# Transformer decoder: attention blocks, mixture of experts and windowed local layers

A Trainium2 kernel in raw Bass, and a series of changes to it. Each change is traced through the code, then its result is given.

The kernel keeps `X` in SBUF and takes it through attention blocks, a mixture of experts and six local layers, with one instruction stream per engine and counting semaphores between them. In the D core each of 32 steps `u` has PE put scores in `PQ[:, u % 2, :]`, DVE subtract the maximum into `PD4`, ACT apply `Exp`, PE transpose into `PR`, ACT copy to `PTD4`, and PE multiply with `VD4` into `PS`, which DVE normalises into `OD3`. For every four steps PE transposes `OD3` through `PR`, ACT copies it to `OTD3`, PE applies `WDO` into `PQ` bank 2 or 3, and DVE adds the result to `X`. Every eight steps `d_project` refills those same two banks with projections, which ACT and DVE evacuate. In the local layers `f_project` multiplies projections in `PQ` by the tables in `TABF` on DVE, and GPSIMD adds the two products.

## The inputs

The reference program's inputs, by name, type and shape:

~~~text
x: float32 [4, 256, 128]
ctx_1024: float32 [4, 1601, 128]
L0_attn_Wq: float32 [128, 128]
L0_attn_bq: float32 [128]
L0_attn_Wk: float32 [128, 128]
L0_attn_bk: float32 [128]
L0_attn_Wv: float32 [128, 128]
L0_attn_bv: float32 [128]
L0_attn_rel_emb: float32 [16, 511]
L0_xattn_hW: float32 [128, 128]
L0_xattn_hb: float32 [128]
L0_xattn_cW: float32 [128, 128]
L0_xattn_cb: float32 [128]
L0_xattn_qW: float32 [128, 128]
L0_xattn_qb: float32 [128]
L0_xattn_kW: float32 [128, 128]
L0_xattn_kb: float32 [128]
L0_xattn_vW: float32 [128, 128]
L0_xattn_vb: float32 [128]
L0_xattn_oW: float32 [128, 128]
L0_xattn_ob: float32 [128]
L0_ffn_centroids: float32 [8, 128]
L0_ffn_ln_g: float32 [8, 128]
L0_ffn_ln_b: float32 [8, 128]
L0_ffn_W1: float32 [8, 128, 512]
L0_ffn_b1: float32 [8, 512]
L0_ffn_W2: float32 [8, 512, 128]
L0_ffn_b2: float32 [8, 128]
L1_attn_w_qkv: float32 [3072, 128]
L1_attn_w_out: float32 [128, 1024]
L1_attn_ln_w: float32 [128]
L1_attn_ln_b: float32 [128]
L1_xattn_Wq: float32 [128, 128]
L1_xattn_Wk: float32 [128, 128]
L1_xattn_Wv: float32 [128, 128]
L1_xattn_Wo: float32 [128, 128]
L1_ffn_Wqkv: float32 [6, 128, 3072]
L1_ffn_q_scale: float32 [6, 64]
L1_ffn_k_scale: float32 [6, 64]
L1_ffn_Wo: float32 [6, 1024, 128]
L1_ffn_ln_g: float32 [6, 128]
L1_ffn_ln_b: float32 [6, 128]
L1_ffn_W1: float32 [6, 128, 682]
L1_ffn_b1: float32 [6, 682]
L1_ffn_W2: float32 [6, 341, 128]
L1_ffn_b2: float32 [6, 128]
~~~

## The kernel

This version passes the check below. Parts that the changes do not touch are left out, as marked.

~~~python
from contextlib import ExitStack
import concourse.bass as bass
from concourse import mybir
F32 = mybir.dt.float32
BF16 = mybir.dt.bfloat16
ACT = mybir.ActivationFunctionType
ALU = mybir.AluOpType
AXX = mybir.AxisListType.X
P = 128
T = 1024
HC = 512
NB = 4
SEQ = 256
EPS = 1e-5
BIG = 3.0e38
AH, ADK = 16, 8
SK = 1601
KT = (SK + P - 1) // P
KLAST = SK - (KT - 1) * P
XSCALE = 1.0 / float(P) ** 0.5
NE, FF = 8, 512
FT = FF // P
NH, DH = 16, 64
CH = NH * DH // P
DEPTH, WIN = 6, 32
GI = 341
GT = 3
QK_SCALE = 8.0
SEGF = P + WIN
V_BQ, V_BK, V_BV, V_HB, V_QB, V_KB, V_CB, V_VB, V_OB, V_LW, V_LB = range(11)
V_EG, V_EB, V_EB2, V_EB1 = 11, 19, 27, 35
NVEC = V_EB1 + NE * FT
L_G, L_B, L_B2, L_B1A, L_B1G = 0, 1, 2, 3, 6
NLV = 9
C_ID, C_MEAN, C_BLK, C_HM, C_PR, C_MD, C_MF, C_ROT = 0, 128, 256, 384, 400, 432, 560, 880
NCST = C_ROT + 4 * 2 * DH
def ln_steps(name, exact):
    return [f"{name}.{s}" for s in ["mean", "xc", "sq", "var", "rs"] + ["rc"] * exact + ["out"]]
def pairs(name, what):
    return [f"{name}.{w}{e}" for w in what for e in ("", "e")]
CHAIN = (ln_steps("A", True) + pairs("A", "qkv") + [f"A.{w}{j}" for j in range(2) for w in ("rc", "on", "ot", "res")]
# ... lines 42 to 48 left out
AT = {n: i for i, n in enumerate(CHAIN)}
LAYER = (["shift", "v", "core", "wo", "woe", "shift2"] + ln_steps("f", False) + ["aff", "ffn", "w2", "w2e"])
LAT = {n: i for i, n in enumerate(LAYER)}
def decoder(nc, xT, cst, vec, wa, rel, ctxT, ctxN, wb, cen, we1, we2, wd, we, lvec, wfq, scl, wfo, wf1, wf2, out):
    with ExitStack() as ctx:
        def sb(name, cols, dt=F32):
            return ctx.enter_context(nc.sbuf_tensor(name, [P, cols], dt))
        def sem(name):
            return ctx.enter_context(nc.semaphore(name))
        X, XC, SQ, RS, XN, XI = (sb(n, T) for n in ("X", "XC", "SQ", "RS", "XN", "XI"))
        CST = sb("CST", NCST)
        VEC = sb("VEC", NVEC)
        LV = sb("LV", NLV)
        LV6 = sb("LV6", DEPTH * NLV)
        IDB = sb("IDB", P, BF16)
        MDB = sb("MDB", P, BF16)
        MFB = sb("MFB", 2 * SEGF, BF16)
        small = sb("small", 256)
        W_A = sb("W_A", 3 * P)
        W_B = sb("W_B", 7 * P)
        W_E = sb("W_E", 4 * P)
        CEN = sb("CEN", NE)
        MOE = sb("MOE", 2 * NE * FF)
        REL = sb("REL", AH * 3 * P)
        WORK = sb("WORK", 13060 + 11600)
# ... lines 74 to 78 left out
        def carve(at, cols):
            return WORK[:, at:at + cols], at + cols
# ... lines 81 to 97 left out
        QA, KA, VA = XI[:, :], SQ[:, :], RS[:, :]
        VA3 = VA.rearrange("p (t d) -> p t d", d=P)
        ON_A = XC[:, 0:512].rearrange("p (n q m) -> p n q m", n=2, q=2)
# ... lines 101 to 122 left out
        OH = OHW.bitcast(BF16).rearrange("p (e t) -> p e t", e=NE)
        assert a <= 13060 + 11600
        OHT = small[:, 192:224].bitcast(BF16).rearrange("p (h a e) -> p h a e", h=2, e=NE)
        WDQ = REL[:, 0:3 * NH * DH]
        WDO = REL[:, 3 * NH * DH:3 * NH * DH + CH * P].rearrange("p (c d) -> p c d", c=CH)
# ... lines 128 to 155 left out
        OTF = REL[:, 0:CH * HC].rearrange("p (c t) -> p c t", c=CH)
        ONF = REL[:, CH * HC:CH * HC + 2 * 2 * P].rearrange("p (n q m) -> p n q m", n=2, q=2)
# ... lines 158 to 166 left out
        TABF = XN[:, 0:512].rearrange("p (n q d) -> p n q d", n=4, q=2)
        NSQ, NRM, NRC = (XN[:, 512 + 128 * z:640 + 128 * z].rearrange("p (w n h) -> p w n h", w=2, n=4) for z in range(3))
        WFQ = MOE[:, 0:3072]
        WFO = MOE[:, 5120:6144].rearrange("p (c d) -> p c d", c=CH)
# ... lines 171 to 173 left out
        PS = [ctx.enter_context(nc.psum_tensor(f"ps{i}", [P, 512], F32)) for i in range(2)]
        PQ = ctx.enter_context(nc.psum_tensor("pq", [P, 4, 512], F32))
        PR = [ctx.enter_context(nc.psum_tensor(f"pr{i}", [P, 512], F32)) for i in range(2)]
# ... lines 177 to 181 left out
        x_s, x_mx, x_nb1, x_nb2, x_e, x_t, x_pta, x_ptd, x_o, x_rc, x_on, x_ot, x_at = (
            sem(f"x_{n}") for n in "s mx nb1 nb2 e t pta ptd o rc on ot at".split())
        c_xe, c_h, c_r, c_y, c_ye, c_acc = (sem(f"c_{n}") for n in "xe h r y ye acc".split())
        d_p, d_va, d_vd, d_s, d_mx, d_sub, d_e, d_t, d_pt, d_o, d_rc, d_on, d_wo, d_res, d_one = (
            sem(f"d_{n}") for n in "p va vd s mx sub e t pt o rc on wo res one".split())
        f_lv, f_tab, f_qp, f_sq, f_red, f_nrm, f_gd, f_rc1, f_t2, f_t1, f_add, f_km, f_v, f_va, f_vd, f_qt, f_ke = (
            sem(f"f_{n}") for n in "lv tab qp sq red nrm gd rc1 t2 t1 add km v va vd qt ke".split())
        f_s, f_mx, f_sub, f_e, f_t, f_pt, f_o, f_rc, f_on, f_g, f_a, f_ge, f_hh = (
            sem(f"f_{n}") for n in "s mx sub e t pt o rc on g a ge hh".split())
        ld_lv, ld_fq, ld_fo, ld_f1 = (sem(f"ld_{n}") for n in "lv fq fo f1".split())
        stored = sem("stored")
        d_jobs = []
        for u in range(32 + 4):
            d_jobs += [("p", u - 1)] * (1 <= u <= 32) + [("o", u // 4 - 1, g) for g in range(2) if u >= 6 and u % 4 == 2 + g]
        d_job = {j: n for n, j in enumerate(d_jobs)}
        f_jobs = []
        for u in range(32 + 4):
            f_jobs += [("p", u - 2)] * (2 <= u <= 33) + [("o", (u - 4) // 2)] * (u >= 5 and u % 2 == 1)
        f_job = {j: n for n, j in enumerate(f_jobs)}
        block = ctx.enter_context(nc.Block())
        HALVES = range(2)
        def cols(h):
            return slice(h * HC, (h + 1) * HC)
        def at(t, h):
            return t[:, cols(h)] if t.shape[1] == T else t[:, :]
        def turn(eng, h, name):
            if AT[name]:
                eng.wait_ge(half[h], AT[name])
        def ln_pe(pe, name, src, halves=HALVES, turn=turn):
            for h in halves:
                turn(pe, h, f"{name}.mean")
                nc.tensor.matmul(PS[h][:, :], mean_w, at(src, h), start=True, stop=True).then_inc(half[h], 1)
            for h in halves:
                turn(pe, h, f"{name}.var")
                nc.tensor.matmul(PS[h][:, :], mean_w, SQ[:, cols(h)], start=True, stop=True).then_inc(half[h], 1)
        def ln_act(act, name, exact, halves=HALVES, turn=turn):
            for h in halves:
                turn(act, h, f"{name}.sq")
                nc.scalar.activation(SQ[:, cols(h)], XC[:, cols(h)], ACT.Square).then_inc(half[h], 1)
            for h in halves:
                turn(act, h, f"{name}.rs")
                nc.scalar.activation(RS[:, cols(h)], PS[h][:, :], ACT.Sqrt if exact else ACT.Abs_reciprocal_sqrt,
                                     bias=eps_ap).then_inc(half[h], 1)
        def ln_dve(dve, name, src, dst, exact, halves=HALVES, turn=turn):
            for h in halves:
                turn(dve, h, f"{name}.xc")
                nc.vector.tensor_tensor(XC[:, cols(h)], at(src, h), PS[h][:, :], ALU.subtract).then_inc(half[h], 1)
            for h in halves:
                if exact:
                    turn(dve, h, f"{name}.rc")
                    nc.vector.reciprocal(RS[:, cols(h)], RS[:, cols(h)]).then_inc(half[h], 1)
            for h in halves:
                turn(dve, h, f"{name}.out")
                nc.vector.tensor_tensor(at(dst, h), XC[:, cols(h)], RS[:, cols(h)], ALU.mult).then_inc(half[h], 1)
        eps_ap = small[:, 255:256]
        def proj_pe(pe, name, w, src):
            for h in HALVES:
                turn(pe, h, name)
                nc.tensor.matmul(PS[h][:, :], w, src[:, cols(h)], start=True, stop=True).then_inc(half[h], 1)
        def bias_act(act, name, dst, col):
            for h in HALVES:
                turn(act, h, name)
                if col is None:
                    ins = nc.scalar.activation(dst[:, cols(h)], PS[h][:, :], ACT.Copy)
                else:
                    ins = nc.scalar.activation(dst[:, cols(h)], PS[h][:, :], ACT.Identity, bias=VEC[:, col:col + 1])
                ins.then_inc(half[h], 1)
        def add_dve(dve, name, dst, col, other):
            for h in HALVES:
                turn(dve, h, name)
                if col is None:
                    ins = nc.vector.tensor_tensor(dst[:, cols(h)], PS[h][:, :], other[:, cols(h)], ALU.add)
                else:
                    ins = nc.vector.scalar_tensor_tensor(dst[:, cols(h)], PS[h][:, :], VEC[:, col:col + 1],
                                                         other[:, cols(h)], ALU.add, ALU.add)
                ins.then_inc(half[h], 1)
        def x_pe(pe, k, W):
# ... lines 259 to 274 left out
                def transposed(g):
                    if g == 1:
                        if n:
                            pe.wait_ge(x_ptd, n)
                    elif 3 * n + g:
                        pe.wait_ge(x_pta, (3 * n, 0, 3 * n + 1, 3 * n + 2)[g])
                    for j in range(4 * g, min(4 * g + 4, KT)):
                        rows = P if j < KT - 1 else KLAST
                        last = nc.tensor.transpose(PR[g % 2][0:rows, (j % 4) * P:(j % 4 + 1) * P],
                                                   PX3[:, t % 2, j * P:j * P + rows], ident)
                    last.then_inc(x_t, 1)
# ... lines 286 to 305 left out
            def turn_over(t):
                pe.wait_ge(x_on, 8 * k + t + 1)
                nc.tensor.transpose(PS[t // 4][:, P:2 * P], ONX3[:, t % 2, :], ident).then_inc(x_ot, 1)
            for t in range(8):
                scores(t)
# ... lines 311 to 317 left out
        def x_act(act, k):
            def take(u):
                act.wait_ge(x_ot, 8 * k + u + 1)
                nc.scalar.activation(XA[:, u * P:(u + 1) * P], PS[u // 4][:, P:2 * P], ACT.Copy).then_inc(x_at, 1)
            for t in range(9):
                if t >= 2:
                    take(t - 2)
                if t:
                    n = 8 * k + t - 1
                    for g in range(3):
# ... lines 328 to 330 left out
                        nc.scalar.activation(PTX4[:, (t - 1) % 2, 4 * g:4 * g + 4, :],
                                             PR[g % 2][:, :].rearrange("p (j q) -> p j q", q=P), ACT.Copy).then_inc(x_pta, 1)
                if t < 8:
                    n = 8 * k + t
# ... lines 335 to 341 left out
        def x_dve(dve, k):
            for t in range(9):
                if t < 8:
# ... lines 345 to 352 left out
                    nc.vector.tensor_scalar(small[:, 16 + t:17 + t], small[:, 8 + t:9 + t], small[:, 40 + t:41 + t],
                                            XSCALE, ALU.add, ALU.mult).then_inc(x_nb2, 1)
                if t:
                    n, u = 8 * k + t - 1, t - 1
                    dve.wait_ge(x_t, 4 * n + 4)
                    if n >= 2:
                        dve.wait_ge(x_o, n - 1)
                    nc.vector.tensor_copy(PTX4[0:KLAST, u % 2, 12, :], PR[1][0:KLAST, 0:P]).then_inc(x_ptd, 1)
                    dve.wait_ge(x_e, n + 1)
                    nc.vector.reciprocal(small[:, 32 + u:33 + u], small[:, 24 + u:25 + u]).then_inc(x_rc, 1)
# ... lines 363 to 368 left out
        def PFS(n):
            return PF3[:, n, :].rearrange("p (q k) -> p q k", q=2)[:, :, 0:SEGF]
        F_BASE = len(CHAIN)
        F_END = F_BASE + DEPTH * len(LAYER)
        def fturn(eng, p, layer, name):
            eng.wait_ge(half[p], layer * len(LAYER) + (F_BASE + LAT[name]))
        SLOTS = 4 * CH // 2 + 8
        TAIL = ["wo", "woe", "shift2", "f.mean", "f.xc", "f.sq", "f.var", "f.rs", "f.out", "aff", "ffn0", "ffn1", "ffn2", "w2", "w2e"]
        def local_layers(eng, project, core, tail):
            project(0, 0, lambda slot: None)
            def tail_of(p, layer):
                return lambda slot: tail(TAIL[slot], p, layer) if slot < len(TAIL) else None
# ... lines 381 to 429 left out
        def _(pool):
            pool.wait_ge(ld_c, 16)
            for b in range(NB):
# ... lines 433 to 436 left out
                nc.gpsimd.tensor_tensor(KM4[:, b % 2, :, :],
                                        KA[:, b * SEQ:(b + 1) * SEQ].unsqueeze(1).to_broadcast([P, AH, SEQ]),
                                        head_mask.unsqueeze(2).to_broadcast([P, AH, SEQ]), ALU.mult).then_inc(a_km, 1)
            def f_project(p, layer, between):
                base = layer * 32 + 16 * p
                def add(v):
                    w, n, c = v // 8, v % 8 // 2, v % 2 * 512
                    dst = (KN3, QN3)[w][:, n, c:c + 512]
                    pool.wait_ge(f_t1, base + (v + 1))
                    nc.gpsimd.tensor_tensor(dst, dst, T2F3[:, v % 2, :], ALU.add).then_inc(f_add, 1)
                def normalise(n):
                    k = KN3[:, n, :].rearrange("p (h k) -> p h k", k=DH)
                    pool.wait_ge(f_rc1, layer * 4 + (2 * p + 1))
                    pool.wait_ge(f_add, base + 8)
                    nc.gpsimd.tensor_tensor(k, k, NRC[:, 0, n, :].unsqueeze(2).to_broadcast([P, NH, DH]), ALU.mult).then_inc(f_km, 1)
                for v in range(2 * 8):
                    add(v)
# ... lines 454 to 459 left out
        def _(pe):
# ... lines 461 to 472 left out
            def a_scores(u):
                b, hp, q = u // 16, u // 2 % 8, u % 2
                if u % 16 == 0:
                    pe.wait_ge(half[b // 2], AT["A.ve"] + 1)
                    pe.wait_ge(a_km, b + 1)
                if u >= 2:
                    pe.wait_ge(a_ns, u - 1)
                nc.tensor.matmul(PQ[:, u % 2, :], QA[:, (2 * b + q) * P:(2 * b + q + 1) * P],
                                 KM4[:, b % 2, 2 * hp:2 * hp + 2, :], start=True, stop=True).then_inc(a_s, 1)
            def a_transpose(u):
                pe.wait_ge(a_e, u + 1)
                if u >= 2:
                    pe.wait_ge(a_pt, u - 1)
                for i in range(2):
                    for k in range(2):
                        last = nc.tensor.transpose(PR[u % 2][:, (2 * i + k) * P:(2 * i + k + 1) * P],
                                                   PA4[:, u % 2, i, k * P:(k + 1) * P], ident)
                last.then_inc(a_t, 1)
# ... lines 491 to 502 left out
            def a_out(b):
                turn(pe, b // 2, f"A.ot{b % 2}")
                for q in range(2):
                    last = nc.tensor.transpose(PS[b // 2][:, q * P:(q + 1) * P], ON_A[:, b % 2, q, :], ident)
                last.then_inc(half[b // 2], 1)
# ... lines 508 to 553 left out
            def w2(u):
                e = u // 2
                pe.wait_ge(c_r, 4 * u + 4)
                if u >= 2:
                    pe.wait_ge(c_ye, u - 1)
                for j in range(FT):
                    last = nc.tensor.matmul(PR[u % 2][:, :], W2M[:, e, j, :], HM4[:, u % 2, j, :], start=(j == 0), stop=(j == FT - 1))
                last.then_inc(c_y, 1)
# ... lines 562 to 569 left out
                    w2(u - 1)
            w2(2 * NE - 1)
            ln_pe(pe, "D", X)
            ln_pe(pe, "D2", XN)
            pe.wait_ge(ld_d, 16)
            def d_project(g):
                if g == 0:
                    for h in HALVES:
                        turn(pe, h, "E.mean")
                for w in range(12):
                    n = 12 * g + w
                    bank = PQ[:, 2 + n % 2, :]
                    if w == 0 and g >= 2:
                        pe.wait_ge(d_res, 2 * g - 2)
                    if n >= 2:
                        pe.wait_ge(d_va if n % 2 == 0 else d_vd, n // 2)
                    if w < 8:
                        for k in range(2):
                            c = 2 * (w // 2) + k + (w % 2) * CH
                            last = nc.tensor.matmul(bank[:, k * 256:(k + 1) * 256], WDQ[:, c * P:(c + 1) * P],
                                                    XD[:, 256 * g:256 * (g + 1)], start=True, stop=True)
                    else:
                        b0 = 256 * g + P * ((w - 8) // 2)
                        last = nc.tensor.matmul(bank, XD[:, b0:b0 + P],
                                                WDQ[:, 2 * NH * DH + 512 * (w % 2):2 * NH * DH + 512 * (w % 2) + 512],
                                                start=True, stop=True)
                    last.then_inc(d_p, 1)
            for u in range(32 + 5):
                if u < 32:
                    g, n, q = u // 8, u // 4, u % 4
                    if u % 8 == 0:
                        d_project(g)
                        pe.wait_ge(d_va, 6 * (g + 1))
                        pe.wait_ge(d_vd, 6 * (g + 1))
                    if u >= 2:
                        pe.wait_ge(d_sub, u - 1)
                    nc.tensor.matmul(PQ[:, u % 2, :], IDB[:, :], MDB[:, :].unsqueeze(1).to_broadcast([P, 4, P]),
                                     start=True, stop=False)
                    for i in range(4):
                        r, c, b0 = 64 * (q % 2), 4 * (q // 2) + i, P * (n % 2)
# ... lines 610 to 612 left out
                if 0 <= u - 1 < 32:
                    v = u - 1
                    job = d_job["p", v]
                    pe.wait_ge(d_e, v + 1)
                    if job >= 2:
                        pe.wait_ge(d_pt, job - 1)
                    for i in range(4):
                        last = nc.tensor.transpose(PR[job % 2][:, i * P:(i + 1) * P], PD4[:, v % 2, i, :], ident)
                    last.then_inc(d_t, 1)
                if 0 <= u - 2 < 32:
                    v = u - 2
                    pe.wait_ge(d_pt, d_job["p", v] + 1)
                    if v >= 2:
                        pe.wait_ge(d_on, v - 1)
                    for i in range(4):
                        last = nc.tensor.matmul(PS[v % 2][:, i * (DH + 1):(i + 1) * (DH + 1)], PTD4[:, v % 2, i, :],
                                                VD4[:, v // 4 % 4, 2 * (4 * (v % 4 // 2) + i) + v % 2, :], start=True, stop=True)
                    last.then_inc(d_o, 1)
                if 6 <= u < 36 and u % 4 >= 2:
                    n, g = u // 4 - 1, u % 4 - 2
                    job = d_job["o", n, g]
                    pe.wait_ge(d_on, 4 * n + 4)
                    pe.wait_ge(d_pt, job - 1)
                    for i in range(4):
                        c = 4 * g + i
                        last = nc.tensor.transpose(PR[job % 2][:, i * P:(i + 1) * P], OD3[:, n % 2, c * P:(c + 1) * P], ident)
                    last.then_inc(d_t, 1)
                if u >= 8 and u % 4 == 0:
                    n = u // 4 - 2
                    pe.wait_ge(d_pt, d_job["o", n, 1] + 1)
                    if n >= 2:
                        pe.wait_ge(d_res, n - 1)
                    for h in (d_va, d_vd):
                        pe.wait_ge(h, 6 * (min(u, 31) // 8 + 1))
                    for c in range(CH):
                        last = nc.tensor.matmul(PQ[:, 2 + n % 2, 0:P], WDO[:, c, :], OTD3[:, c, :], start=(c == 0), stop=(c == CH - 1))
                    last.then_inc(d_wo, 1)
            pe.wait_ge(d_res, 8)
            ln_pe(pe, "E", X)
            pe.wait_ge(ld_e, 16)
            proj_pe(pe, "E.q", W_E[:, 0:P], XN)
# ... lines 654 to 673 left out
            def f_core(p, layer):
# ... lines 675 to 679 left out
                def transpose_qk(k):
                    j, c = k // 8, k % 8
                    pe.wait_ge(f_km, layer * 8 + (4 * p + 2 * j + 2))
                    if k == 0:
                        pe.wait_ge(f_add, layer * 32 + (16 * p + 16))
                        pe.wait_ge(half[p], layer * len(LAYER) + (F_BASE + LAT["core"]))
                    else:
                        pe.wait_ge(f_ke, kbase + k)
                    for i, src in enumerate((QN3, QN3, KN3, KN3)):
                        last = nc.tensor.transpose(PS[p][:, i * P:(i + 1) * P], src[:, 2 * j + i % 2, c * P:(c + 1) * P], ident)
                    last.then_inc(f_qt, 1)
                transpose_qk(0)
                for u in range(32 + 4):
# ... lines 693 to 704 left out
                    if 0 <= u - 2 < 32:
# ... lines 706 to 708 left out
                        if job >= 2:
                            pe.wait_ge(f_pt, jbase + (job - 1))
                        for i in range(3):
                            last = nc.tensor.transpose(PR[job % 2][:, i * P:(i + 1) * P],
# ... lines 713 to 726 left out
                    if u >= 5 and u % 2 == 1:
                        k = (u - 4) // 2
                        job = f_job["o", k]
                        pe.wait_ge(f_on, kbase + (k + 1))
                        pe.wait_ge(f_pt, jbase + (job - 1))
                        for q in range(2):
                            last = nc.tensor.transpose(PR[job % 2][:, q * P:(q + 1) * P], ONF[:, k % 2, q, :], ident)
                        last.then_inc(f_t, 1)
            def f_tail(name, p, layer):
# ... lines 736 to 747 left out
                elif name.startswith("ffn"):
# ... lines 749 to 753 left out
                    else:
                        pe.wait_ge(f_hh, layer * 6 + (3 * p + i))
                    nc.tensor.matmul(PR[0][0:m, :], WF1[:, GI + i * P:GI + i * P + m], xs, start=True, stop=True).then_inc(f_g, 1)
                    nc.tensor.matmul(PR[1][0:m, :], WF1[:, i * P:i * P + m], xs, start=True, stop=True).then_inc(f_a, 1)
                elif name == "w2":
                    fturn(pe, p, layer, "w2")
# ... lines 760 to 765 left out
        def _(act):
# ... lines 767 to 792 left out
            for e in range(NE):
                for h in HALVES:
                    turn(act, h, f"C.be{e}")
                    nc.scalar.activation(OH[:, e, cols(h)], PS[h][:, :], ACT.Copy).then_inc(half[h], 1)
            for u in range(2 * NE):
                for j in range(FT):
# ... lines 799 to 804 left out
            ln_act(act, "D2", False)
            def d_evac(g):
                for w in range(0, 12, 2):
                    act.wait_ge(d_p, 12 * g + w + 1)
                    if w < 8:
                        dst = QD3[:, w:w + 2, :].rearrange("p c t -> p (c t)")
                        src = PQ[:, 2, :]
                    else:
                        dst = VD4[:, (2 * g + (w - 8) // 2) % 4, 0:8, 0:DH]
                        src = PQ[:, 2, :].rearrange("p (h k) -> p h k", k=DH)
                    nc.scalar.activation(dst, src, ACT.Copy).then_inc(d_va, 1)
            act.wait_ge(d_one, 1)
            for u in range(32 + 4):
                if u < 32 and u % 8 == 0:
                    d_evac(u // 8)
                if 0 <= u - 1 < 32:
                    v = u - 1
                    job = d_job["p", v]
                    act.wait_ge(d_t, job + 1)
                    if v >= 2:
                        act.wait_ge(d_o, v - 1)
                    nc.scalar.activation(PTD4[:, v % 2, :, :], PR[job % 2][:, :].rearrange("p (i q) -> p i q", i=4),
                                         ACT.Copy).then_inc(d_pt, 1)
                if u < 32:
                    act.wait_ge(d_sub, u + 1)
                    nc.scalar.activation(PD4[:, u % 2, :, :], PD4[:, u % 2, :, :], ACT.Exp, scale=XSCALE).then_inc(d_e, 1)
                if u >= 6 and u % 4 >= 2:
                    n, g = u // 4 - 1, u % 4 - 2
                    job = d_job["o", n, g]
                    act.wait_ge(d_t, job + 1)
                    if n:
                        act.wait_ge(d_wo, n)
                    nc.scalar.activation(OTD3[:, 4 * g:4 * g + 4, :], PR[job % 2][:, :].rearrange("p (i q) -> p i q", i=4),
                                         ACT.Copy).then_inc(d_pt, 1)
            ln_act(act, "E", False)
            bias_act(act, "E.qe", XQ, None)
            bias_act(act, "E.we", XW, None)
            x_act(act, 1)
            bias_act(act, "E.ve", XI, None)
            ln_act(act, "F", False)
            def f_project(p, layer, between):
                base = layer * 32 + 16 * p
                for v in range(SLOTS):
                    if v < 16:
                        act.wait_ge(f_qp, base + (v + 1))
                        if v >= 2:
                            act.wait_ge(f_red, base + (v - 1))
                        nc.scalar.activation(SQF3[:, v % 2, :], PQ[:, v % 4, :], ACT.Square).then_inc(f_sq, 1)
                    elif v % 2 == 0:
                        act.wait_ge(f_v, layer * 16 + (8 * p + v - 15))
                        nc.scalar.activation(VF4[:, (v - 16) // 2, 0:8, 0:DH], PQ[:, v % 4, :].rearrange("p (h k) -> p h k", k=DH),
                                             ACT.Copy).then_inc(f_va, 1)
                    if v in (8, 16):
                        w = v // 16
# ... lines 859 to 861 left out
            def f_core(p, layer):
# ... lines 863 to 865 left out
                def take_qk(k):
                    act.wait_ge(f_qt, kbase + (k + 1))
                    if k >= 2:
                        act.wait_ge(f_s, base + (2 * k - 2))
                    nc.scalar.activation(QTF3[:, k % 2, :], PS[p][:, 0:SEQ], ACT.Copy)
                    for r in range(2):
                        rows = slice(64 * r, 64 * r + 64)
                        last = nc.scalar.activation(KPF4[rows, k % 2, r, WIN:WIN + SEQ], PS[p][rows, SEQ:2 * SEQ], ACT.Copy)
                    last.then_inc(f_ke, 1)
                take_qk(0)
                for u in range(32 + 4):
                    if u < 32 and u % 2 == 0 and u // 2 + 1 < 16:
                        take_qk(u // 2 + 1)
                    if 0 <= u - 2 < 32:
                        v = u - 2
                        job = f_job["p", v]
                        act.wait_ge(f_t, jbase + (job + 1))
                        if v >= 2:
                            act.wait_ge(f_o, base + (v - 1))
                        nc.scalar.activation(PTF4[:, v % 2, :, :], PR[job % 2][:, 0:3 * P].rearrange("p (i q) -> p i q", i=3),
                                             ACT.Copy).then_inc(f_pt, 1)
                    if u < 32:
                        act.wait_ge(f_sub, base + (u + 1))
                        nc.scalar.activation(PFS(u % 3), PFS(u % 3), ACT.Exp, scale=QK_SCALE).then_inc(f_e, 1)
                    if u >= 5 and u % 2 == 1:
                        k = (u - 4) // 2
                        job = f_job["o", k]
                        act.wait_ge(f_t, jbase + (job + 1))
                        nc.scalar.activation(OTF[:, k % 8, (k // 8) * SEQ:(k // 8 + 1) * SEQ], PR[job % 2][:, 0:SEQ],
                                             ACT.Copy).then_inc(f_pt, 1)
            def f_tail(name, p, layer):
                if name == "f.sq":
# ... lines 898 to 902 left out
                elif name.startswith("ffn"):
                    i = int(name[3])
                    m = min(P, GI - i * P)
                    act.wait_ge(f_g, layer * 6 + (3 * p + i + 1))
                    nc.scalar.activation(GF3[0:m, i, :], PR[0][0:m, :], ACT.Gelu, bias=LV[0:m, L_B1G + i:L_B1G + i + 1]).then_inc(f_ge, 1)
            local_layers(act, f_project, f_core, f_tail)
        @block.vector
        def _(dve):
            dve.wait_ge(ld_c, 16)
            nc.vector.tensor_copy(IDB[:, :], ident).then_inc(cast, 1)
            nc.vector.memset(small[:, 224:256], EPS).then_inc(cast, 1)
            nc.vector.memset(small[:, 0:192], 0.0).then_inc(cast, 1)
# ... lines 915 to 919 left out
            for h in HALVES:
                turn(dve, h, "A.qe")
                nc.vector.tensor_scalar(QA[:, cols(h)], PS[h][:, :], VEC[:, V_BQ:V_BQ + 1], ADK ** -0.5,
                                        ALU.add, ALU.mult).then_inc(half[h], 1)
            dve.wait_ge(ld_rel, 16)
            def a_out(b):
                h, j = b // 2, b % 2
                r = small[:, 128 + 32 * j:160 + 32 * j]
                turn(dve, h, f"A.rc{j}")
                dve.wait_ge(a_e, 16 * (b + 1))
                nc.vector.reciprocal(r, small[:, 64 + 32 * j:96 + 32 * j]).then_inc(half[h], 1)
                turn(dve, h, f"A.on{j}")
                dve.wait_ge(a_o, 16 * (b + 1))
                nc.vector.tensor_tensor(ON_A[:, j, :, :].rearrange("p q (h k) -> p (q h) k", k=ADK),
                                        PQ[:, 2 + j, 0:2 * P].rearrange("p (x k) -> p x k", k=ADK),
                                        r.unsqueeze(2).to_broadcast([P, 2 * AH, ADK]), ALU.mult).then_inc(half[h], 1)
            def a_residual(b):
                h, j = b // 2, b % 2
                turn(dve, h, f"A.res{j}")
                x = X[:, b * SEQ:(b + 1) * SEQ]
                nc.vector.scalar_tensor_tensor(x, PS[h][:, 0:SEQ], VEC[:, V_BV:V_BV + 1], x, ALU.add, ALU.add).then_inc(half[h], 1)
            for u in range(64 + 2):
# ... lines 942 to 953 left out
                if u >= 1 and u - 1 < 64:
                    v = u - 1
                    dve.wait_ge(a_t, v + 1)
                    if v >= 2:
                        dve.wait_ge(a_o, v - 1)
                    nc.vector.tensor_copy(PTA4[:, v % 2, :, :], PR[v % 2][:, :].rearrange("p (j q) -> p j q", j=4)).then_inc(a_pt, 1)
                if u >= 18 and (u - 18) % 16 == 0:
                    a_out((u - 18) // 16)
# ... lines 962 to 981 left out
            for h in HALVES:
# ... lines 983 to 988 left out
                turn(dve, h, "C.eq")
                nc.vector.tensor_tensor(lg, ps, mx.unsqueeze(2).to_broadcast([P, 4, NE]), ALU.is_equal).then_inc(half[h], 1)
                turn(dve, h, "C.pr")
                nc.vector.tensor_tensor(lg, lg, prio, ALU.mult).then_inc(half[h], 1)
                turn(dve, h, "C.m2")
                nc.vector.tensor_reduce(m2, lg, AXX, ALU.max).then_inc(half[h], 1)
                turn(dve, h, "C.oh")
                nc.vector.tensor_tensor(OHT[:, h, :, :], lg, m2.unsqueeze(2).to_broadcast([P, 4, NE]), ALU.is_equal).then_inc(half[h], 1)
            def expert_in(u):
                e, h = u // 2, u % 2
                if u < 2:
                    dve.wait_ge(half[h], AT["C.core"])
                else:
                    dve.wait_ge(c_h, 4 * (u - 1))
                nc.vector.tensor_scalar(XE3[:, u % 2, :], XI[:, cols(h)], VEC[:, V_EG + e:V_EG + e + 1],
                                        VEC[:, V_EB + e:V_EB + e + 1], ALU.mult, ALU.add).then_inc(c_xe, 1)
            expert_in(0)
            expert_in(1)
            for u in range(2 * NE):
# ... lines 1008 to 1013 left out
                nc.vector.scalar_tensor_tensor(YE3[:, u % 2, :], PR[u % 2][:, :], VEC[:, V_EB2 + e:V_EB2 + e + 1],
                                               OH[:, e, cols(h)], ALU.add, ALU.mult).then_inc(c_ye, 1)
                dve.wait_ge(c_ye, u + 1)
                nc.vector.tensor_tensor(X[:, cols(h)], X[:, cols(h)], YE3[:, u % 2, :], ALU.add).then_inc(c_acc, 1)
# ... lines 1018 to 1026 left out
            for h in HALVES:
                turn(dve, h, "D.aff")
                nc.vector.tensor_scalar(XD4[:, :, 2 * h:2 * h + 2, :], XI[:, cols(h)].rearrange("p (i n b) -> p n i b", i=2, n=8),
                                        VEC[:, V_LW:V_LW + 1], VEC[:, V_LB:V_LB + 1], ALU.mult, ALU.add).then_inc(half[h], 1)
            nc.vector.memset(VD4[:, :, :, DH:DH + 1], 1.0).then_inc(d_one, 1)
            def d_evac(g):
                for w in range(1, 12, 2):
                    dve.wait_ge(d_p, 12 * g + w + 1)
                    if w < 8:
                        ins = nc.vector.tensor_copy(KD3[:, w - 1:w + 1, :].rearrange("p c t -> p (c t)"), PQ[:, 3, :])
                    else:
                        ins = nc.vector.tensor_copy(VD4[:, (2 * g + (w - 8) // 2) % 4, 8:16, 0:DH],
                                                    PQ[:, 3, :].rearrange("p (h k) -> p h k", k=DH))
                    ins.then_inc(d_vd, 1)
            X4 = X[:, :].rearrange("p (i b) -> p i b", i=4)
            for u in range(32 + 5):
                if u < 32:
# ... lines 1044 to 1050 left out
                    if u >= 2:
                        dve.wait_ge(d_t, d_job["p", u - 2] + 1)
                    nc.vector.tensor_tensor(PD4[:, u % 2, :, :], s4, mx.unsqueeze(2).to_broadcast([P, 4, P]),
                                            ALU.subtract).then_inc(d_sub, 1)
                if 0 <= u - 2 < 32:
                    v = u - 2
                    n = v // 4
                    rc = small[:, 72 + 4 * (v % 2):76 + 4 * (v % 2)]
                    o4 = PS[v % 2][:, 0:4 * (DH + 1)].rearrange("p (i k) -> p i k", i=4)
                    dve.wait_ge(d_o, v + 1)
                    nc.vector.reciprocal(rc.unsqueeze(2), o4[:, :, DH:DH + 1]).then_inc(d_rc, 1)
                    dve.wait_ge(d_rc, v + 1)
                    if n >= 2:
                        dve.wait_ge(d_t, d_job["o", n - 2, 1] + 1)
                    nc.vector.tensor_tensor(OD3[:, n % 2, :].rearrange("p (c r k) -> p r c k", r=2, k=DH)[:, v % 2, 4 * (v % 4 // 2):4 * (v % 4 // 2) + 4, :],
                                            o4[:, :, 0:DH], rc.unsqueeze(2).to_broadcast([P, 4, DH]), ALU.mult).then_inc(d_on, 1)
                if u >= 8 and u % 4 == 0:
                    n = u // 4 - 2
                    x4 = X4[:, :, 32 * n:32 * n + 32]
                    dve.wait_ge(d_wo, n + 1)
                    nc.vector.tensor_tensor(x4, x4, PQ[:, 2 + n % 2, 0:P].rearrange("p (i b) -> p i b", i=4), ALU.add).then_inc(d_res, 1)
            dve.wait_ge(d_res, 8)
            ln_dve(dve, "E", X, XN, False)
            nc.vector.memset(small[:, 40:48], 0.0).then_inc(cast, 1)
            dve.wait_ge(cast, 6)
            x_dve(dve, 1)
            for h in HALVES:
                turn(dve, h, "E.core")
                dve.wait_ge(x_at, 8 + 4 * (h + 1))
                nc.vector.memset(small[:, 48 + h:49 + h], 0.0).then_inc(half[h], 1)
# ... lines 1081 to 1088 left out
            def shift(p):
                y, xs = (z[:, cols(p)].rearrange("p (j t) -> p j t", j=2) for z in (YF, XSF))
                nc.vector.tensor_copy(xs[0:64], y[0:64])
                nc.vector.memset(xs[64:128, :, 0:1], 0.0)
                return nc.vector.tensor_copy(xs[64:128, :, 1:SEQ], y[64:128, :, 0:SEQ - 1])
            def f_project(p, layer, between):
# ... lines 1095 to 1097 left out
                if p == 0:
                    nc.vector.tensor_tensor(TABF, CST[:, C_ROT:C_ROT + 4 * P].rearrange("p (n q d) -> p n q d", n=4, q=2),
                                            LQ6[:, bass.ds(layer * (4 * DH), 4 * DH)].rearrange("p (n d) -> p n d", n=4)
                                            .unsqueeze(2).to_broadcast([P, 4, 2, DH]), ALU.mult).then_inc(f_tab, 1)
                    dve.wait_ge(f_tab, layer + 1)
                for v in range(SLOTS):
                    if v < 16:
                        w, n, c = v // 8, v % 8 // 2, v % 2
                        raw = PQ[:, v % 4, :].rearrange("p (h s k) -> p h s k", s=2, k=DH // 2)
                        tab = [TABF[:, 2 * (1 - w) + z, n % 2, :].rearrange("p (s k) -> p s k", s=2) for z in range(2)]
                        t1 = (KN3, QN3)[w][:, n, c * 512:(c + 1) * 512].rearrange("p (h s k) -> p h s k", s=2, k=DH // 2)
                        t2 = T2F3[:, v % 2, :].rearrange("p (h s k) -> p h s k", s=2, k=DH // 2)
                        dve.wait_ge(f_sq, base + (v + 1))
                        nc.vector.tensor_reduce(NSQ[:, w, n, 8 * c:8 * c + 8], SQF3[:, v % 2, :].rearrange("p (h k) -> p h k", k=DH),
                                                AXX, ALU.add).then_inc(f_red, 1)
                        if v >= 2:
                            dve.wait_ge(f_add, base + (v - 1))
                        for s in range(2):
                            last = nc.vector.tensor_tensor(t2[:, :, s, :], raw[:, :, 1 - s, :],
                                                           tab[1][:, s, :].unsqueeze(1).to_broadcast([P, 8, DH // 2]), ALU.mult)
                        last.then_inc(f_t2, 1)
                        nc.vector.tensor_tensor(t1.rearrange("p h s k -> p h (s k)"), raw.rearrange("p h s k -> p h (s k)"),
                                                TABF[:, 2 * (1 - w), n % 2, :].unsqueeze(1).to_broadcast([P, 8, DH]),
                                                ALU.mult).then_inc(f_t1, 1)
                    elif v % 2:
                        dve.wait_ge(f_v, layer * 16 + (8 * p + v - 15))
                        nc.vector.tensor_copy(VF4[:, (v - 16) // 2, 8:16, 0:DH], PQ[:, v % 4, :].rearrange("p (h k) -> p h k", k=DH)).then_inc(f_vd, 1)
                    if v in (9, 17):
                        w = v // 17
                        m = layer * 4 + (2 * p + w + 1)
                        dve.wait_ge(f_nrm, m)
                        nc.vector.tensor_scalar(NRM[:, w, :, :], NRM[:, w, :, :], 1e-12, None, ALU.max).then_inc(f_gd, 1)
# ... lines 1130 to 1136 left out
            def f_core(p, layer):
# ... lines 1138 to 1140 left out
                for u in range(32 + 4):
# ... lines 1142 to 1153 left out
                    if u >= 4 and u % 2 == 0 and u - 3 < 32:
# ... lines 1155 to 1157 left out
                        dve.wait_ge(f_o, base + (2 * k + 2))
                        nc.vector.reciprocal(rc.unsqueeze(2), o4[:, :, DH:DH + 1]).then_inc(f_rc, 1)
                        dve.wait_ge(f_rc, kbase + (k + 1))
                        if k >= 2:
                            dve.wait_ge(f_t, jbase + (f_job["o", k - 2] + 1))
                        nc.vector.tensor_tensor(ONF[:, k % 2, :, :].rearrange("p q (i k) -> p (q i) k", k=DH), o4[:, :, 0:DH],
                                                rc.unsqueeze(2).to_broadcast([P, 4, DH]), ALU.mult).then_inc(f_on, 1)
                fturn(dve, p, layer, "core")
                nc.vector.memset(small[:, 48:49], 0.0).then_inc(half[p], 1)
            def f_tail(name, p, layer):
# ... lines 1168 to 1178 left out
                elif name == "f.out":
                    nc.vector.tensor_tensor(xs, xc, RS[:, cols(p)], ALU.mult).then_inc(half[p], 1)
                elif name == "aff":
                    dve.wait_ge(f_lv, layer + 4)
                    nc.vector.tensor_scalar(xs, xs, LV[:, L_G:L_G + 1], LV[:, L_B:L_B + 1], ALU.mult, ALU.add).then_inc(half[p], 1)
                elif name.startswith("ffn"):
                    i = int(name[3])
# ... lines 1186 to 1188 left out
                    nc.vector.scalar_tensor_tensor(HF3[0:m, i, :], PR[1][0:m, :], LV[0:m, L_B1A + i:L_B1A + i + 1], GF3[0:m, i, :],
                                                   ALU.add, ALU.mult).then_inc(f_hh, 1)
                    if i == GT - 1:
                        fturn(dve, p, layer, "ffn")
# ... lines 1193 to 1200 left out
def kernel(**inputs):
# ... lines 1202 to 1207 left out
    def cols(*vs):
        return np.stack(vs, axis=1)
# ... lines 1210 to 1215 left out
    cst[:, C_PR:C_PR + 4 * NE] = np.tile(NE - np.arange(NE), 4)[None, :]
# ... lines 1217 to 1279 left out
    for name, arr in arrays.items():
        arr = np.ascontiguousarray(arr)
        given[f"in_{name}"] = arr
        args.append(nc.dram_tensor(f"in_{name}", arr.shape, _mybir.dt.from_np(arr.dtype), kind="ExternalInput").ap())
    outT = nc.dram_tensor("out_T", (P, T), F32, kind="ExternalOutput").ap()
# ... lines 1285 to 1288 left out
~~~

## The check

Each version is built for the chip and then run in the instruction-level simulator with its race detector on. The run must end, and the outputs must be finite and agree with the reference within bounds. A version can fail by a data race (a PSUM bank conflict among them), a semaphore race, a deadlock, NaN or inf, wrong values, a read of memory that it has not written, or a refusal by the build. The simulator fills memory that was never written with NaN and refuses most reads of bytes that still belong to an earlier tile.

## Change 1, to the kernel above

~~~diff
--- before.py
+++ after.py
@@ -191,8 +191,8 @@
         ld_lv, ld_fq, ld_fo, ld_f1 = (sem(f"ld_{n}") for n in "lv fq fo f1".split())
         stored = sem("stored")
         d_jobs = []
-        for u in range(32 + 4):
-            d_jobs += [("p", u - 1)] * (1 <= u <= 32) + [("o", u // 4 - 1, g) for g in range(2) if u >= 6 and u % 4 == 2 + g]
+        for u in range(32 + 3):
+            d_jobs += [("p", u - 1)] * (1 <= u <= 32) + [("o", u // 4 - 1, g) for g in range(2) if u >= 6 and (u - 3) % 4 == 3]
         d_job = {j: n for n, j in enumerate(d_jobs)}
         f_jobs = []
         for u in range(32 + 4):
@@ -579,8 +579,8 @@
                 for w in range(12):
                     n = 12 * g + w
                     bank = PQ[:, 2 + n % 2, :]
-                    if w == 0 and g >= 2:
-                        pe.wait_ge(d_res, 2 * g - 2)
+                    if w == 0 and g:
+                        pe.wait_ge(d_res, 2 * g - 1)
                     if n >= 2:
                         pe.wait_ge(d_va if n % 2 == 0 else d_vd, n // 2)
                     if w < 8:
@@ -594,7 +594,7 @@
                                                 WDQ[:, 2 * NH * DH + 512 * (w % 2):2 * NH * DH + 512 * (w % 2) + 512],
                                                 start=True, stop=True)
                     last.then_inc(d_p, 1)
-            for u in range(32 + 5):
+            for u in range(32 + 4):
                 if u < 32:
                     g, n, q = u // 8, u // 4, u % 4
                     if u % 8 == 0:
@@ -628,17 +628,16 @@
                         last = nc.tensor.matmul(PS[v % 2][:, i * (DH + 1):(i + 1) * (DH + 1)], PTD4[:, v % 2, i, :],
                                                 VD4[:, v // 4 % 4, 2 * (4 * (v % 4 // 2) + i) + v % 2, :], start=True, stop=True)
                     last.then_inc(d_o, 1)
-                if 6 <= u < 36 and u % 4 >= 2:
-                    n, g = u // 4 - 1, u % 4 - 2
-                    job = d_job["o", n, g]
+                if u >= 6 and (u - 3) % 4 == 3:
+                    n = (u - 3) // 4
                     pe.wait_ge(d_on, 4 * n + 4)
-                    pe.wait_ge(d_pt, job - 1)
-                    for i in range(4):
-                        c = 4 * g + i
-                        last = nc.tensor.transpose(PR[job % 2][:, i * P:(i + 1) * P], OD3[:, n % 2, c * P:(c + 1) * P], ident)
-                    last.then_inc(d_t, 1)
-                if u >= 8 and u % 4 == 0:
-                    n = u // 4 - 2
+                    for g in range(2):
+                        job = d_job["o", n, g]
+                        pe.wait_ge(d_pt, job - 1)
+                        for i in range(4):
+                            c = 4 * g + i
+                            last = nc.tensor.transpose(PR[job % 2][:, i * P:(i + 1) * P], OD3[:, n % 2, c * P:(c + 1) * P], ident)
+                        last.then_inc(d_t, 1)
                     pe.wait_ge(d_pt, d_job["o", n, 1] + 1)
                     if n >= 2:
                         pe.wait_ge(d_res, n - 1)
@@ -815,8 +814,11 @@
                     nc.scalar.activation(dst, src, ACT.Copy).then_inc(d_va, 1)
             act.wait_ge(d_one, 1)
             for u in range(32 + 4):
-                if u < 32 and u % 8 == 0:
-                    d_evac(u // 8)
+                if u < 32:
+                    if u % 8 == 0:
+                        d_evac(u // 8)
+                    act.wait_ge(d_sub, u + 1)
+                    nc.scalar.activation(PD4[:, u % 2, :, :], PD4[:, u % 2, :, :], ACT.Exp, scale=XSCALE).then_inc(d_e, 1)
                 if 0 <= u - 1 < 32:
                     v = u - 1
                     job = d_job["p", v]
@@ -825,17 +827,15 @@
                         act.wait_ge(d_o, v - 1)
                     nc.scalar.activation(PTD4[:, v % 2, :, :], PR[job % 2][:, :].rearrange("p (i q) -> p i q", i=4),
                                          ACT.Copy).then_inc(d_pt, 1)
-                if u < 32:
-                    act.wait_ge(d_sub, u + 1)
-                    nc.scalar.activation(PD4[:, u % 2, :, :], PD4[:, u % 2, :, :], ACT.Exp, scale=XSCALE).then_inc(d_e, 1)
-                if u >= 6 and u % 4 >= 2:
-                    n, g = u // 4 - 1, u % 4 - 2
-                    job = d_job["o", n, g]
-                    act.wait_ge(d_t, job + 1)
-                    if n:
-                        act.wait_ge(d_wo, n)
-                    nc.scalar.activation(OTD3[:, 4 * g:4 * g + 4, :], PR[job % 2][:, :].rearrange("p (i q) -> p i q", i=4),
-                                         ACT.Copy).then_inc(d_pt, 1)
+                if u >= 6 and (u - 3) % 4 == 3:
+                    n = (u - 3) // 4
+                    for g in range(2):
+                        job = d_job["o", n, g]
+                        act.wait_ge(d_t, job + 1)
+                        if n:
+                            act.wait_ge(d_wo, n)
+                        nc.scalar.activation(OTD3[:, 4 * g:4 * g + 4, :], PR[job % 2][:, :].rearrange("p (i q) -> p i q", i=4),
+                                             ACT.Copy).then_inc(d_pt, 1)
             ln_act(act, "E", False)
             bias_act(act, "E.qe", XQ, None)
             bias_act(act, "E.we", XW, None)
@@ -1064,8 +1064,8 @@
                         dve.wait_ge(d_t, d_job["o", n - 2, 1] + 1)
                     nc.vector.tensor_tensor(OD3[:, n % 2, :].rearrange("p (c r k) -> p r c k", r=2, k=DH)[:, v % 2, 4 * (v % 4 // 2):4 * (v % 4 // 2) + 4, :],
                                             o4[:, :, 0:DH], rc.unsqueeze(2).to_broadcast([P, 4, DH]), ALU.mult).then_inc(d_on, 1)
-                if u >= 8 and u % 4 == 0:
-                    n = u // 4 - 2
+                if u >= 6 and (u - 3) % 4 == 3 and u - 3 < 32:
+                    n = (u - 3) // 4
                     x4 = X4[:, :, 32 * n:32 * n + 32]
                     dve.wait_ge(d_wo, n + 1)
                     nc.vector.tensor_tensor(x4, x4, PQ[:, 2 + n % 2, 0:P].rearrange("p (i b) -> p i b", i=4), ALU.add).then_inc(d_res, 1)
~~~

In the D core, both output transposes and the `WDO` matmul of one `n` move into a single iteration, the `Exp` moves ahead of the `PTD4` copy, and the `d_res` wait in `d_project` changes. Two things are to be checked: whether the new `d_jobs` order matches the order in which PE fills and ACT empties `PR`, and whether `d_res` at `2 * g - 1` covers every pending read of `PQ` bank 2.

At u equal to 6 `d_jobs` lists p 5, o (0, 0) and o (0, 1) as jobs 5, 6 and 7, and p 6 follows as job 8. PE transposes `v = u - 1`, then g 0 and g 1. ACT copies `PTD4`, then both halves of `OTD3`. All three use `(u - 3) % 4 == 3`, so u runs 6, 10 to 34 for each. Numbering and issue order agree, and `d_pt` at `job - 1` covers job - 2, the previous user of `PR[job % 2]`. The moved `Exp` waits for `d_sub` at u + 1, which DVE raises ahead of its `d_wo` wait in the same u, so no circle forms.

`d_project(g)` runs at u = 8g. The `WDO` matmuls stand at u = 4n + 6, so those before it end at n = 2g - 2, a bank 2 job. A `d_res` count of 2g - 1 includes its residual. DVE issues that residual at u = 8g - 2, ahead of `d_evac(g)`, so the count is reachable. ACT's own reads of bank 2 are counted by `d_va` at 6g.

Verdict: it passes the check.

Result: the version passed the check.

## Change 2, to the kernel above

~~~diff
--- before.py
+++ after.py
@@ -1112,9 +1112,8 @@
                                                 AXX, ALU.add).then_inc(f_red, 1)
                         if v >= 2:
                             dve.wait_ge(f_add, base + (v - 1))
-                        for s in range(2):
-                            last = nc.vector.tensor_tensor(t2[:, :, s, :], raw[:, :, 1 - s, :],
-                                                           tab[1][:, s, :].unsqueeze(1).to_broadcast([P, 8, DH // 2]), ALU.mult)
+                        last = nc.vector.tensor_tensor(t2, raw[:, :, ::-1, :],
+                                                           tab[1].unsqueeze(1).to_broadcast([P, 8, 2, DH // 2]), ALU.mult)
                         last.then_inc(f_t2, 1)
                         nc.vector.tensor_tensor(t1.rearrange("p h s k -> p h (s k)"), raw.rearrange("p h s k -> p h (s k)"),
                                                 TABF[:, 2 * (1 - w), n % 2, :].unsqueeze(1).to_broadcast([P, 8, DH]),
~~~

The two half-width multiplies that fill `t2` in the vector engine's `f_project` become one multiply that reads `raw` through a reversed `s` axis. Two things are to be checked: whether `raw[:, :, ::-1, :]` is a pattern that the build accepts for `tensor_tensor`, and whether each half of `t2` receives the opposite half of `raw` times its own half of `tab[1]`.

`raw` is `PQ[:, v % 4, :]` seen as 8 heads of 2 halves of 32, so its free steps are 64, 32 and 1. The slice `::-1` starts at element 32 and has a step of -32 with a count of 2. That leaves three free dimensions, with partitions still in dim 0. The multiply that builds `TABF` already gives `nc.vector.tensor_tensor` an operand of three free dimensions, `LQ6` broadcast to `[P, 4, 2, DH]`. The Trainium skill's page "SBUF — State Buffer" describes an SBUF or PSUM operand as one start address with pairs of step and count, and reports VectorE SBUF reads with a backward step. `raw` is the only PSUM input, so the pattern is a legal one.

For each head, `t2` half 0 receives `raw` half 1 times `tab[1]` half 0, and `t2` half 1 receives `raw` half 0 times `tab[1]` half 1. The loop wrote `raw[:, :, 1 - s, :]` times `tab[1][:, s, :]`, the same pairs. `f_t2` still rises once per `v`, the `f_add` wait still precedes the write to `T2F3[:, v % 2, :]`, and GPSIMD still reads it after `f_t1`.

Verdict: it passes the check.

Result: the version passed the check.

## Change 3, on top of change 2

~~~diff
--- before.py
+++ after.py
@@ -191,8 +191,8 @@
         ld_lv, ld_fq, ld_fo, ld_f1 = (sem(f"ld_{n}") for n in "lv fq fo f1".split())
         stored = sem("stored")
         d_jobs = []
-        for u in range(32 + 4):
-            d_jobs += [("p", u - 1)] * (1 <= u <= 32) + [("o", u // 4 - 1, g) for g in range(2) if u >= 6 and u % 4 == 2 + g]
+        for u in range(32 + 3):
+            d_jobs += [("p", u - 1)] * (1 <= u <= 32) + [("o", u // 4 - 1, g) for g in range(2) if u >= 6 and (u - 3) % 4 == 3]
         d_job = {j: n for n, j in enumerate(d_jobs)}
         f_jobs = []
         for u in range(32 + 4):
~~~

The `d_jobs` list is rebuilt so that both output jobs of one `n` are numbered in the same iteration, while the engine loops keep their text. Two things are to be checked: whether the `d_pt` wait before each transpose covers the last ACT read of `PR[job % 2]` in the order the jobs are issued, and whether every `d_t` wait counts the transpose whose result is read next.

At u equal to 10 the list now numbers p 9, o (1, 0) and o (1, 1) as 11, 12 and 13, and p 10 and p 11 become 14 and 15. The loops still take g 1 one iteration later: jobs 11 and 12 at u 10, then 14 and 13 at u 11, then 15 at u 12. Thirteen copies precede p 10's, so its copy brings `d_pt` to 14, and o (1, 1)'s copy brings it to 15. Job 15 overwrites `PR[1]`, where job 13 lies, after waiting for 14. Its `d_e` wait for 12 ends at ACT's `Exp` of u 11, which also precedes job 13's copy. PE can therefore write the bank while ACT reads it. At u 8 job 9 has the same shortfall, but PE first waits for `d_va` 12, raised behind job 7's copy.

For `d_t`, p 10's copy asks for 15 transposes, which includes o (1, 1). Job 13's copy asks for only 14, but follows that wait on ACT. DVE's short count of 8 for o (0, 1) follows its wait for 11. The unordered write to `PR[1]` remains.

Verdict: it fails with a data race.

Result: the version failed with a data race.

~~~text
PsumBankConflict: PSUM bank conflict (core 0): PE WRITE(pr1) and the earlier Activation READ(pr1) both use PSUM bank 7, partitions 0-31, and nothing orders them: the earlier instruction is Activation instruction #325 and engine PE is only synchronized with Activation instructions through #324. Two engines may not access one 2048-byte PSUM bank within the same 32-partition quadrant at the same time, reads included and whether or not their bytes overlap (here partitions 0-127 on Activation and 0-127 on PE): the bank is one single-ported RAM per partition and the hardware does not arbitrate. On trn2 the NEFF runs to completion and NRT reports TRAINIUM_NC_ERROR_TYPE_PSUM_COLLISION (NRT_EXEC_COMPLETED_WITH_ERR, code 1004), a colliding read can return corrupted data and a colliding Activation or DVE write is mostly dropped; measured for every pairing of a PE write, an Activation read or write and a DVE read or write in one block, clean across quadrants and across banks. Order the two with a semaphore wait, or put them on different banks. (neuron-cc's scheduler fences such pairs, in a pass concourse does not run; Tile serializes the accesses to each PSUM bank.)
[cut]
~~~

## Change 4, on top of change 1

~~~diff
--- before.py
+++ after.py
@@ -579,8 +579,8 @@
                 for w in range(12):
                     n = 12 * g + w
                     bank = PQ[:, 2 + n % 2, :]
-                    if w == 0 and g:
-                        pe.wait_ge(d_res, 2 * g - 1)
+                    if w == 0 and g >= 2:
+                        pe.wait_ge(d_res, 2 * g - 2)
                     if n >= 2:
                         pe.wait_ge(d_va if n % 2 == 0 else d_vd, n // 2)
                     if w < 8:
~~~

The wait at the head of `d_project` goes back to `d_res` at `2 * g - 2`, taken only from `g` equal to 2. Two things are to be checked: whether another PE wait orders the residual read of `PQ[:, 2, 0:P]` for `n` 0 before `d_project(1)` writes that bank, and whether `2 * g - 2` counts every bank 2 residual issued before the later calls.

`d_project(1)` runs at u 8, and its first matmul writes columns 0 to 255 of `PQ` bank 2. DVE reads columns 0 to 127 there in the residual of `n` 0, late in its iteration u 6, once `d_wo` is 1. Before u 8 PE has waited for `d_on` 4, `d_sub` 6 and `d_e` 7. The `Exp` behind `d_e` 7 needs `d_sub` 7, which DVE raises at u 6 before the two normalising instructions and the residual. At n equal to 12 the only wait left is `d_va` 6, raised by `d_evac(0)`. PE has taken no `d_res` wait at all, so nothing orders the residual's read before the write, in one bank and the same partitions.

The later calls fall short as well. Ahead of g 2 the `WDO` matmuls at u 6, 10 and 14 include n 2 on bank 2, while `2 * g - 2` counts only n 0 and 1. Ahead of g 3 the count of 4 omits n 4. The call at g 1 is met first because u 8 precedes u 16 and 24.

Verdict: it fails with a data race.

Result: the version failed with a data race.

~~~text
PsumBankConflict: PSUM bank conflict (core 0): PE WRITE(pq) and the earlier DVE READ(pq) both use PSUM bank 4, partitions 0-31, and nothing orders them: the earlier instruction is DVE instruction #523 and engine PE is only synchronized with DVE instructions through #520. Two engines may not access one 2048-byte PSUM bank within the same 32-partition quadrant at the same time, reads included and whether or not their bytes overlap (here partitions 0-127 on DVE and 0-127 on PE): the bank is one single-ported RAM per partition and the hardware does not arbitrate. On trn2 the NEFF runs to completion and NRT reports TRAINIUM_NC_ERROR_TYPE_PSUM_COLLISION (NRT_EXEC_COMPLETED_WITH_ERR, code 1004), a colliding read can return corrupted data and a colliding Activation or DVE write is mostly dropped; measured for every pairing of a PE write, an Activation read or write and a DVE read or write in one block, clean across quadrants and across banks. Order the two with a semaphore wait, or put them on different banks. (neuron-cc's scheduler fences such pairs, in a pass concourse does not run; Tile serializes the accesses to each PSUM bank.)
[cut]
~~~

## Change 5, on top of change 1

~~~diff
--- before.py
+++ after.py
@@ -1112,9 +1112,8 @@
                                                 AXX, ALU.add).then_inc(f_red, 1)
                         if v >= 2:
                             dve.wait_ge(f_add, base + (v - 1))
-                        for s in range(2):
-                            last = nc.vector.tensor_tensor(t2[:, :, s, :], raw[:, :, 1 - s, :],
-                                                           tab[1][:, s, :].unsqueeze(1).to_broadcast([P, 8, DH // 2]), ALU.mult)
+                        last = nc.vector.tensor_tensor(t2, raw[:, :, ::-1, :],
+                                                           tab[1].unsqueeze(1).to_broadcast([P, 8, 2, DH // 2]), ALU.mult)
                         last.then_inc(f_t2, 1)
                         nc.vector.tensor_tensor(t1.rearrange("p h s k -> p h (s k)"), raw.rearrange("p h s k -> p h (s k)"),
                                                 TABF[:, 2 * (1 - w), n % 2, :].unsqueeze(1).to_broadcast([P, 8, DH]),
~~~

One `tensor_tensor` over a reversed view of `raw` replaces the loop over `s` that wrote `t2` in the vector engine's `f_project`. Two things are to be checked: whether the reversed view starts at the second half and steps back so that `t2` gets the same products as before, and whether `raw`, `t2` and the broadcast `tab[1]` each fit the dimensions the instruction can encode.

Each head in `raw` holds 64 columns, split by `s` into 0 to 31 and 32 to 63. The view `raw[:, :, ::-1, :]` begins at column 32 and moves back by 32, while `k` still runs forward. Columns 0 to 31 of `t2` thus get `raw` columns 32 to 63 times `tab[1]` columns 0 to 31, and columns 32 to 63 get `raw` columns 0 to 31 times `tab[1]` columns 32 to 63. These are the products of `1 - s` with `s`, and 8 × 2 × 32 covers all 512 columns once.

The free patterns, as step and count, are (64, 8), (-32, 2), (1, 32) for `raw`, (64, 8), (32, 2), (1, 32) for `t2`, and (0, 8), (32, 2), (1, 32) for `tab[1]`. The Trainium skill's page "DVE: scalar operands, raw-bit mode, write accounting and state across instructions" gives the tensor-tensor layout three 3-D patterns, so each operand fits. Only `raw` lies in PSUM. The single instruction carries the one `f_t2` increment per `v`, and the next one still raises `f_t1` for GPSIMD.

Verdict: it passes the check.

Result: the version passed the check.
